# A change to a kernel

A Trainium2 kernel in raw Bass for eight cores. Each change is traced through the code before it is run; then its result is given, and at the end why.

## The inputs

From the reference program:

~~~python
kernel_name = 'mk_adaln_d2_jaxref_r8_e6a54d'
~~~

The reference program's inputs, by name, type and shape, before any split over the cores:

~~~text
L0_attn_x: float32 [8, 512, 128]
L0_attn_W_qkv: float32 [128, 384]
L0_attn_b_qkv: float32 [384]
L0_attn_W_out: float32 [128, 128]
L0_attn_b_out: float32 [128]
L0_ffn_gate_w: float32 [8, 128]
L0_ffn_rms_w: float32 [128]
L0_ffn_W1: float32 [8, 352, 128]
L0_ffn_W2: float32 [8, 352, 128]
L0_ffn_W3: float32 [8, 128, 352]
L0_c: float32 [8, 128]
L0_wmod: float32 [128, 768]
L1_attn_Wq: float32 [128, 128]
L1_attn_bq: float32 [128]
L1_attn_Wk: float32 [128, 128]
L1_attn_bk: float32 [128]
L1_attn_Wv: float32 [128, 1024]
L1_attn_bv: float32 [1024]
L1_attn_gamma: float32 [128]
L1_attn_beta: float32 [128]
L1_ffn_w_gate: float32 [352, 128]
L1_ffn_w_up: float32 [352, 128]
L1_ffn_w_down: float32 [128, 352]
L1_c: float32 [8, 128]
L1_wmod: float32 [128, 768]
~~~

## The kernel

This version passes the check below. Parts that the changes do not touch are left out, as marked.

~~~python
import math
from contextlib import ExitStack
import concourse.bass as bass
from concourse import mybir
F32 = mybir.dt.float32
F32R = mybir.dt.float32r
BF16 = mybir.dt.bfloat16
U32 = mybir.dt.uint32
ALU = mybir.AluOpType
ACT = mybir.ActivationFunctionType
AX = mybir.AxisListType
CORES = 8
P = 128
S, D = 512, 128
TB = S // P
E, DE = 8, 352
EH = E // 2
CH = [128, 128, 96]
# ... lines 19 to 36 stand in the diff
        self.keep = {"MC": 13 * BANK, "HT": 38 * BANK, "M": 4 * BANK, "KB": 2 * BANK, "K": 2 * BANK, "Q": BANK,
                     "S": [0] * self.tiles if causal else [2 * BANK, 0, 0, 0]}
        self.score_rows = [[(3, 0)], [(2, 0)], [(1, 0), (0, 256)]] if causal else [[(q, 0)] for q in reversed(range(TB))]
        self.score_tiles = [(n, i) for n in range(len(self.score_rows)) for i in range(self.per)]
        self.units = [[(0, 0)], [(1, 0)], [(2, 0), (3, 256)]] if causal else [[(k, 0)] for k in range(TB)]
        starts = [sum(self.width(v) for v in range(u)) for u in range(len(self.units))]
        self.starts, self.columns = starts, starts[-1] + self.width(len(self.units) - 1)
# ... lines 44 to 51 stand in the diff
        k, c = self.units[u][-1]
        return c + S - self.first_query(k)
    def tasks(self, early, between):
        order, behind, credit = list(early), [], 0.0
        given, cost = 1.2, {"T": 1.0, "PV": 0.5 if self.causal else 0.8, "OT": 1.0}
        def follow():
            nonlocal credit
            credit += given
            while behind and credit >= cost[behind[0][0]]:
                credit -= cost[behind[0][0]]
                order.append(behind.pop(0))
            credit = min(credit, given)
        last = len(self.score_tiles) - 1
        for s in range(self.tiles):
            for n, tile in enumerate(self.score_tiles):
                order.append(("S", s, *tile))
                if n == 1 and s:
                    order.append(("M", s - 1))
                follow()
                if n == 2 and s:
# ... lines 72 to 83 stand in the diff
        while rest:
            order += new[:2] + rest[:1]
            new, rest = new[2:], rest[1:]
        return order + new
    def second(self, s):
        heads = range(s * self.per, (s + 1) * self.per)
        g, full = heads[-1] // 4, heads[-1] % 4 == 3
        order = []
# ... lines 92 to 101 left out
class Slots:
    def __init__(self, banks, ready, read, kinds, layers):
        self.banks, self.count, self.ready, self.read, self.kinds = banks, len(read), ready, read, kinds
        tasks = [(layer, task) for layer, tasks in layers for task in tasks if task[0] in kinds]
        assert len(set(tasks)) == len(tasks)
        self.number = {task: n for n, task in enumerate(tasks)}
class Slot:
# ... lines 109 to 111 left out
        self.bank, self.read = self.slots.banks[:, which, :], self.slots.read[which]
    def wait_free(self, pe):
        wait(pe, self.read, self.n // self.slots.count)
    def made(self, instruction):
        instruction.then_inc(self.slots.ready, 1)
    def wait_ready(self, engine):
        engine.wait_ge(self.slots.ready, self.n + 1)
    def wait_read(self, engine):
        engine.wait_ge(self.read, self.n // self.slots.count + 1)
def columns(half):
# ... lines 122 to 125 left out
def wait_all(engine, waits):
    for semaphore, value in waits:
        engine.wait_ge(semaphore, value)
class Steps:
    def __init__(self, engine, semaphore):
        self.engine, self.semaphore, self.n = engine, semaphore, 0
# ... lines 132 to 137 left out
        self.nc, self.zeros, self.ready = nc, zeros, ready
    def keep(self, pe, bank, columns):
        pe.wait_ge(self.ready, 1)
        for first in range(0, columns, BANK):
            n = min(BANK, columns - first)
            self.nc.tensor.matmul(bank[:, 0:n], self.zeros[:, 0:P], self.zeros[:, 0:n], start=True, stop=True)
def spread(row, blocks=TB):
# ... lines 145 to 147 left out
        last = nc.vector.bn_stats(stats[:, t, :], source(t))
    steps.then(last)
    for t in blocks:
        last = nc.vector.bn_aggr(mv[:, t, :], stats[:, t, :])
# ... lines 152 to 154 left out
        last = nc.vector.tensor_scalar(out[:, t, :], source[:, t, :], mv[:, t, 0:1], rstd[:, t:t + 1],
                                       ALU.subtract, ALU.mult)
    return last
class Rstd:
# ... lines 159 to 162 left out
    def ask(self, variance, eps):
        self.asked += 1
        self.nc.vector.tensor_scalar(variance, variance, eps, None, ALU.add).then_inc(self.var_ready, 1)
# ... lines 166 to 177 left out
        last = nc.vector.scalar_tensor_tensor(out[:, t, :], source[:, t, :], mv[:, t, 0:1], mods[:, 1, :],
                                              ALU.subtract, ALU.mult)
# ... lines 180 to 182 left out
        last = nc.vector.scalar_tensor_tensor(out[:, t, :], out[:, t, :], rstd[:, t:t + 1], mods[:, 0, :],
                                              ALU.mult, ALU.add)
# ... lines 185 to 189 left out
class Quantizer:
    STEPS, SIZE = 8, 4
# ... lines 192 to 230 left out
class AttentionPhase:
    def __init__(self, nc, sb, sem, att, shared, w):
        self.nc, self.att, self.shared, self.w = nc, att, shared, w
        name = att.name
        self.stats = sb(f"{name}_stats", [P, TB, 6])
        self.mv = sb(f"{name}_mv", [P, TB, 2])
        self.rstd = sb(f"{name}_rstd", [P, TB])
        self.vaug = sb(f"{name}_vaug", [P, TB, att.heads, SPARE])
# ... lines 239 to 245 stand in the diff
    def transposed(self, h, u):
        att = self.att
        s, i = divmod(h, att.per)
        return (s * len(att.units) + u) * att.per + i
    def transposed_bank(self, n):
        banks, last = self.shared["banks"], self.transposed(self.att.heads - self.att.per, 0)
        if n < last + T_BANKS:
# ... lines 253 to 261 stand in the diff
        ident = sh["ident"]
        qs, hT, pt, pv = sh["qs"], sh["hT"], sh["pt"], sh["pv"]
        dk = att.dk
        if kind in self.KINDS:
            slot = self.slot(kind, *k)
            bank = slot.bank
            if kind == "HT":
                if k[0] == 0 and not att.causal:
                    sh["clock"].keep(pe, pv, att.keep["HT"])
                pe.wait_ge(sem["hn_ready"], k[0] + 1)
# ... lines 272 to 287 left out
            if kind == "M":
# ... lines 289 to 291 left out
                pe.wait_ge(sem["max_ready"], k[0] + 1)
            if kind == "OT":
                pe.wait_ge(sem["ot_ready"], sum(k) + 1)
            if kind == "P1":
                for g in range(att.groups):
                    self.slot("OT", g, *(k if len(att.halves(g)) > 1 else ())).wait_read(pe)
# ... lines 298 to 304 left out
        if kind in ("QB", "KB"):
            part = columns(k[0])
            last = nc.tensor.matmul(bank[:, part], w["wqk"][:, int(kind == "KB"), :], hT[:, part],
# ... lines 308 to 320 stand in the diff
                                        start=True, stop=True)
# ... lines 322 to 332 stand in the diff
                                        sh["identr"][:, :], start=True, stop=True)
        if kind == "T":
            h, u = k
            n = self.transposed(h, u)
            s = h // att.per
            if h % att.per == 0 and u == 0:
# ... lines 339 to 355 stand in the diff
            if kb == 0:
                self.slot("V", 0).wait_read(pe)
                wait_all(pe, w["vaug_ready"])
                wait(pe, sem["ot_ready"], g)
            u, c = att.place[kb]
            if att.causal:
                pe.wait_ge(sem["masked"], TB * g + kb + 1)
            else:
                pe.wait_ge(sem["p_ready"], self.transposed(4 * g + 3, u) + 1)
            first = att.first_query(kb)
# ... lines 366 to 390 left out
        if kind in self.KINDS:
            slot.made(last)
    def scalar(self, act, kind, *k):
        nc, att, sh, w, sem = self.nc, self.att, self.shared, self.w, self.sem
        if kind == "HT":
# ... lines 396 to 398 left out
            scale, bias = w["affine"]
            part = columns(k[0])
            nc.scalar.activation(sh["hT"][:, part], slot.bank[:, part], ACT.Identity, bias=bias, scale=scale)\
                .then_inc(slot.read, 1)
        if kind in ("QB", "KB"):
            side = int(kind == "KB")
# ... lines 405 to 407 left out
            bias = w["bqk"][:, side:side + 1]
            part = columns(k[0])
            nc.scalar.activation(sh["parts"][:, side, 0, part], slot.bank[:, part], ACT.Identity, bias=bias)\
                .then_inc(sem["high_ready"], 1)
        if kind == "Q":
            slot = self.slot(kind, *k)
# ... lines 414 to 425 stand in the diff
            g = h // 4
            act.wait_ge(sem["t_ready"], n + 1)
            if h % 4 == 0 and u == 0:
                wait(act, sem["pv_ready"], g - 1)
            width, start = att.width(u), att.starts[u]
            nc.scalar.activation(sh["pt"][:, g % 2, h % 4, start:start + width], self.transposed_bank(n)[0][:, 0:width],
                                 ACT.Exp)\
                .then_inc(sem["p_ready"], 1)
        if kind == "PV" and k[1] == TB - 1:
            g = k[0]
            act.wait_ge(sem["pv_ready"], g + 1)
            if g:
                self.slot("OT", g - 1).wait_ready(act)
            for half in att.halves(g):
                part = slice(att.blocks(*half)[0] * P, (att.blocks(*half)[-1] + 1) * P)
                nc.scalar.activation(sh["ot"][:, part], sh["pv"][:, part], ACT.Copy).then_inc(sem["ot_ready"], 1)
        if kind == "P1":
            slot = self.slot(kind, *k)
            slot.wait_ready(act)
            part = slice(att.blocks(*k)[0] * P, (att.blocks(*k)[-1] + 1) * P)
# ... lines 446 to 454 stand in the diff
        if kind in ("QB", "KB"):
            side = int(kind == "KB")
            dve.wait_ge(sem["high_ready"], len(HALVES) * (1 - side) + k[0] + 1)
            part = columns(k[0])
# ... lines 459 to 467 stand in the diff
                last = nc.vector.tensor_tensor(
                    self.vaug[:, t, :, 0:dk], bank[:, t * D:(t + 1) * D].rearrange("p (h d) -> p h d", d=dk),
                    w["bv"][:, :].rearrange("p (h d) -> p h d", d=dk), ALU.add)
            last.then_inc(slot.read, 1)
        if kind == "S":
# ... lines 473 to 480 stand in the diff
                                                          sh["mask"][:, S - keys:S], 1.0, LOWEST, ALU.add, ALU.max, top)
                else:
                    last = nc.vector.tensor_reduce(top, bank[:, c:c + keys], AX.X, ALU.max)
            last.then_inc(slot.read, 1)
        if kind == "MP":
# ... lines 486 to 492 stand in the diff
            dve.wait_ge(sem["max_chain"], s + 1)
            nc.vector.tensor_tensor(parts[:, :, :, 1], self.max[:, s, :, :], parts[:, :, :, 0].bitcast(F32),
                                    ALU.subtract).then_inc(sem["max_ready"], 1)
        if kind == "M":
            s = k[0]
            nc.vector.tensor_tensor(qs[:, s, :], qs[:, s, :].bitcast(F32), bank, ALU.add).then_inc(slot.read, 1)
        if kind == "OT":
            g = k[0]
            if att.causal:
                blocks = att.blocks(*k[1:])
                part = slice(blocks[0], blocks[-1] + 1)
# ... lines 504 to 510 left out
            if g:
                self.slot("OT", g - 1).wait_read(dve)
            nc.vector.reciprocal(r, o[:, :, :, dk]).then_inc(sem["rec_ready"], 1)
            dve.wait_ge(sem["rec_ready"], sum(k) + 1)
            nc.vector.tensor_tensor(dst.rearrange("p q (h d) -> p q h d", d=dk), o[:, :, :, 0:dk],
                                    r.unsqueeze(3).broadcast_to(list(r.shape) + [dk]), ALU.mult)\
                .then_inc(slot.read, 1)
        if kind == "P2":
            wait_all(dve, w["x_biased"])
            part = slice(att.blocks(*k)[0], att.blocks(*k)[-1] + 1)
            nc.vector.tensor_tensor(sh["X"][:, part, :], sh["X"][:, part, :],
                                    bank.rearrange("p (t d) -> p t d", t=TB)[:, part], ALU.add).then_inc(slot.read, 1)
    def gpsimd(self, pool, kind, *k):
        if kind == "T" and self.att.causal and k[0] % 4 == 3:
            att, (h, u) = self.att, k
            g = h // 4
            pool.wait_ge(self.sem["p_ready"], self.transposed(h, u) + 1)
            for kb, c in att.units[u]:
                start = att.starts[u] + c
                p = self.shared["pt"][:, g % 2, :, start:start + P]
                self.nc.gpsimd.affine_select(p, p, [[0, 4], [1, P]], ALU.is_ge, 0.0, base=0, channel_multiplier=-1)\
                    .then_inc(self.sem["masked"], 1)
class MoePhase:
    def __init__(self, nc, sb, sem, shared, w):
        self.nc, self.shared, self.w = nc, shared, w
        banks = shared["banks"]
# ... lines 537 to 549 left out
        self.hot = sb("moe_hot", [P, TB, 2, E])
# ... lines 551 to 553 left out
        self.sem = {n: sem(f"moe_{n}") for n in (
            "chain", "h_ready", "yn_ready", "yT_ready", "y_high_ready", "y_low_ready", "turned", "routed",
            "gap_ready", "half_ready", "gh_chain", "x_gh_ready", "ug_ready", "silu_ready", "hid_ready",
            "down_ready", "down_read")}
    def down_bank(self, e, t):
        return self.misc if e == E - 1 and t < TB // 2 else self.down
    def tensor(self, pe, fp4):
        nc, w, sem, ident = self.nc, self.w, self.sem, self.shared["ident"]
# ... lines 562 to 615 left out
        nc, w, sem = self.nc, self.w, self.sem
# ... lines 617 to 638 left out
        nc, w, sem, X = self.nc, self.w, self.sem, self.shared["X"]
# ... lines 640 to 716 left out
    def gpsimd(self, pool):
        nc, sem, X, mods = self.nc, self.sem, self.shared["X"], self.w["mods"]
        self.w["rstd"].gpsimd(pool, self.rstd[:, 0, :], self.mv[:, 0, :, 1])
        for half in HALVES:
            part = slice(half[0], half[-1] + 1)
# ... lines 722 to 730 left out
        self.nc, self.shared, self.w, self.bank = nc, shared, w, bank
        self.quantize = Quantizer(nc, lambda n, *a: sb("w4_" + n, *a), sem("w4_quantized"), 3 * D)
        self.turned, self.read = sem("w4_turned"), sem("w4_read")
# ... lines 734 to 737 left out
        for step in range(Quantizer.STEPS):
# ... lines 739 to 754 left out
        w, bank = self.w[self.NAMES[n]], self.bank
# ... lines 756 to 762 left out
class Fp4Phase:
    HB = 2
    def __init__(self, nc, sb, sem, shared, w, attention):
        self.nc, self.shared, self.w, self.attention = nc, shared, w, attention
        HB = self.HB
# ... lines 768 to 778 left out
        self.sem = {n: sem(f"f_{n}") for n in (
            "chain", "stored")}
    def slot(self, *task):
        return Slot(self.shared["slots"], "c", *task)
    def half(self, h):
        return range(self.HB * h, self.HB * (h + 1))
    def tensor(self, pe, kind, k, n=0):
        nc, w, sem, ident = self.nc, self.w, self.sem, self.shared["ident"]
        if kind not in ("XT", "GU", "GV", "TR", "DN"):
            return
        slot = self.slot(kind, k)
        bank = slot.bank
# ... lines 791 to 824 left out
    def scalar(self, act, kind, k, n=0):
        nc, sem = self.nc, self.sem
# ... lines 827 to 830 left out
        if kind not in ("XT", "GU", "TR"):
# ... lines 832 to 834 left out
        slot = self.slot(kind, k)
# ... lines 836 to 852 left out
    def norm(self, dve, k, n):
        nc, w, X, blocks = self.nc, self.w, self.shared["X"], self.half(k)
        part = slice(blocks[0], blocks[-1] + 1)
        attn, mods = self.shared["attn"][:, part, :], w["mods"]
        done = self.sem["chain"]
        if n == 0:
            self.attention.slot("OT", k).wait_read(dve)
# ... lines 860 to 880 left out
    def vector(self, dve, kind, k, n=0):
        nc, w, sem, X = self.nc, self.w, self.sem, self.shared["X"]
# ... lines 883 to 893 left out
        if kind == "GV":
# ... lines 895 to 897 left out
            nc.vector.tensor_tensor(self.hid[:, k, :], self.silu[:, k, :], slot.bank[:, 0:DE], ALU.mult)\
                .then_inc(slot.read, 1)
        if kind == "TR" and k == TB - 1:
# ... lines 901 to 905 left out
            nc.vector.tensor_copy(self.hidT[0:CH[2], k % 2, 2, :], src[0:CH[2], 2, :]).then_inc(slot.read, 1)
        if kind == "X":
            slot = self.slot("DN", k)
            part = slice(self.HB * k, self.HB * (k + 1))
            slot.wait_ready(dve)
            nc.vector.tensor_tensor(X[:, part, :], X[:, part, :],
                                    slot.bank[:, 0:self.HB * D].rearrange("p (t d) -> p t d", d=D), ALU.add)\
                .then_inc(slot.read, 1)
    def gpsimd(self, pool, kind, k, n=0):
        if kind == "F1" and n == 3:
            part = slice(self.HB * k, self.HB * (k + 1))
            self.w["rstd"].gpsimd(pool, self.rstd[:, part], self.mv[:, part, 1])
    def sync(self, sp, out):
        for k in range(TB // self.HB):
            self.slot("DN", k).wait_read(sp)
            part = slice(self.HB * k, self.HB * (k + 1))
            sp.dma_start(out.rearrange("(t p) d -> p t d", p=P)[:, part, :], self.shared["X"][:, part, :])\
                .then_inc(self.sem["stored"], 16)
        sp.wait_ge(self.sem["stored"], 16 * (TB // self.HB))
# ... lines 925 to 939 stand in the diff
    sized = Fp4Phase.NORM + Quantizer.SIZE
    c_tasks[at:at] = norm[0][:sized]
    at = len(c_tasks) - 1 - c_tasks[::-1].index(("T", L1.heads - 1, len(L1.units) - 1))
    c_tasks[at:at] = norm[0][sized:]
    at = c_tasks.index(("OT", 1))
    c_tasks[at:at] = [("XT", 0)]
    c_tasks += [("GU", 0), *norm[1][0:2], ("GV", 0), norm[1][2], ("GU", 1), norm[1][3], ("GV", 1)]
    first = [hidden[t][n] for n in range(Quantizer.STEPS) for t in range(2)]
    for step in norm[1][4:]:
# ... lines 949 to 954 left out
    with ExitStack() as ctx:
        def sb(n, shape, dt=F32):
            return ctx.enter_context(nc.sbuf_tensor(n, shape, dt))
        def sem(n):
            return ctx.enter_context(nc.semaphore(n))
        banks = ctx.enter_context(nc.psum_tensor("banks", [P, 8, BANK], F32))[:, :, :]
        layers = [("a", a_tasks), ("c", c_tasks)]
        slots = [Slots(banks[:, 0:S_BANKS, :], sem("scores_ready"), [sem(f"scores{n}_read") for n in range(S_BANKS)],
                       ("KB", "S", "GU", "GV", "TR"), layers),
                 Slots(banks[:, 6:8, :], sem("misc_ready"), [sem(f"misc{n}_read") for n in range(2)],
                       ("MC", "MOD", "HT", "QB", "Q", "K", "V", "M", "OT", "P1", "P2", "XT", "DN"), layers)]
        X = sb("X", [P, TB, D])
# ... lines 967 to 976 stand in the diff
        zeros_bf16 = sb("zeros_bf16", [P, BANK], BF16)
        clock = sh["clock"] = Clock(nc, zeros_bf16, sem("zeros_bf16_ready"))
        modcol = sb("modcol", [P, 2])
# ... lines 980 to 982 left out
        loaded = {n: sem(f"{n}_loaded") for n in
# ... lines 984 to 994 left out
                    "places": sb(f"{n}_places", [P, 2, 2, P], F32R), "q_rows": sb(f"{n}_q_rows", [P, 4]),
                    "wv": sb(f"{n}_wv", [P, D]), "bv": sb(f"{n}_bv", [P, D])}
        a, c = layer_weights("a"), layer_weights("c")
        a["wo"], a["bo"] = sb("a_wo", [P, D]), sb("a_bo", [P, D])
        c["gamma"], c["beta"] = sb("c_gamma", [P, 1]), sb("c_beta", [P, 1])
# ... lines 1000 to 1007 stand in the diff
        with ExitStack() as until_moe:
            def msb(n, shape, dt=F32):
                return until_moe.enter_context(nc.sbuf_tensor(n, shape, dt))
            m = {"raw": msb("w12_raw", [P, 2, EH * DE]), "high": msb("w12_high", [P, 2, E * DE], F32R),
                 "low": msb("w12_low", [P, 2, E * DE], F32R), "w3": msb("w3", [P, 3, E, D])}
            with ExitStack() as first:
                def fsb(n, shape, dt=F32):
                    return first.enter_context(nc.sbuf_tensor(n, shape, dt))
                a_pt = fsb("a_pt", [P, 2, 4, L0.columns])
                A = AttentionPhase(nc, fsb, sem, L0, dict(sh, pt=a_pt), a)
# ... lines 1018 to 1024 stand in the diff
                moe = MoePhase(nc, ssb, sem, sh, m)
                f["wg_raw"], f["wu_raw"], f["wd_raw"] = (
                    ssb("wg_raw", [P, 3 * D]), ssb("wu_raw", [P, 3 * D]), ssb("wd_raw", [P, DE]))
                wv_wide, bv_wide = ssb("wv_wide", [P, 8 * D]), ssb("bv_wide", [P, 8 * D])
                c_places_raw = ssb("c_places_raw", [P, 2, 2, P])
                fp4_weights = Fp4Weights(nc, ssb, sem, sh, f, moe.misc)
        C.shared["pt"] = sb("c_pt", [P, 2, 4, L1.columns])
        fp4 = Fp4Phase(nc, sb, sem, sh, f, C)
# ... lines 1033 to 1046 stand in the diff
                 affine=(c["gamma"][:, 0:1], c["beta"][:, 0:1]), affine_ready=[(loaded["c_second"], 16 * C_SECOND)])
        m.update(small, mods=mods[:, 1], small_loaded=loaded["small"], SMALL=SMALL, low_ready=ready["low"],
                 w3_scaled=ready["w3"])
        f.update(raw_loaded=loaded["raw"], fp4_ready=fp4_weights.read, wd_scaled=ready["wd"], mods=mods[:, 3],
                 )
        column = lambda v: v.rearrange("(p a) -> p a", a=1)
        row = lambda v: v.rearrange("(a n) -> a n", a=1).broadcast_to([P, v.shape[0]])
# ... lines 1054 to 1062 left out
        block = ctx.enter_context(nc.Block())
        @block.sync
        def _(sp):
            sp.dma_start(X[:, :, :], i["x"].rearrange("(t p) d -> p t d", p=P)).then_inc(loaded["x"], 16)
            for dst, src in ((sh["ident"][:, :], i["ident"]), (a["wqk"][:, :, :], i["a_wqk"]),
# ... lines 1068 to 1074 stand in the diff
                             (a["wo"][:, :], i["W_out"]), (a["bo"][:, :], row(i["b_out"]))):
                sp.dma_start(dst, src).then_inc(loaded["second"], 16)
            for n, src in enumerate(("W1T", "W2T")):
                sp.dma_start(m["raw"][:, n, :], i[src][:, 0:EH * DE]).then_inc(loaded["w12_first"], 16)
            for k in range(3):
                sp.dma_start(m["w3"][0:CH[k], k, :, :], i["W3T"][k * P:k * P + CH[k]]).then_inc(loaded["w3"], 16)
            for dst, src in ((small["router"][:, :], i["routerT"]), (small["rms"][:, :], column(i["rms_w"])),
# ... lines 1082 to 1088 stand in the diff
                    sp.wait_ge(ready["low"], EH)
                    for n, src in enumerate(("W1T", "W2T")):
                        sp.dma_start(m["raw"][:, n, :], i[src][:, EH * DE:]).then_inc(loaded["w12_second"], 16)
            x_updated.wait_read(sp)
            sp.wait_ge(ready["raw_zeros"], 2)
            for n, src in (("wg_raw", i["w_gate"]), ("wu_raw", i["w_up"])):
                for k in range(3):
                    sp.dma_start(f[n][0:CH[k], k * D:(k + 1) * D], src[k * P:k * P + CH[k], :])\
                        .then_inc(loaded["raw"], 16)
            sp.dma_start(f["wd_raw"][:, :], i["w_down"]).then_inc(loaded["raw"], 16)
            for dst, src in ((wv_wide[:, :], i["Wv"]), (bv_wide[:, :], row(i["bv"])),
                             (c_places_raw[:, :, :, :], i["c_places"]), (c["beta"][:, :], column(i["beta"])),
                             (c["gamma"][:, :], column(i["gamma"]))):
                sp.dma_start(dst, src).then_inc(loaded["c_second"], 16)
            fp4.sync(sp, out)
        @block.gpsimd
        def _(pool):
            def zeros(n, phase):
                dk = phase.att.dk
                nc.gpsimd.memset(phase.maxparts[:, :, :, :].bitcast(F32), 0.0).then_inc(ready[f"{n}_zeros"], 1)
                nc.gpsimd.memset(phase.vaug[:, :, :, dk + 1:SPARE], 0.0).then_inc(ready[f"{n}_zeros"], 1)
                nc.gpsimd.memset(phase.vaug[:, :, :, dk], 1.0).then_inc(ready[f"{n}_zeros"], 1)
# ... lines 1111 to 1118 left out
            nc.gpsimd.memset(sh["mask"][:, 0:S - P], 0.0).then_inc(ready["mask_zeros"], 1)
            zeros("a", A)
            rstd.gpsimd(pool, A.rstd[:, :], A.mv[:, :, 1])
            for kind, *k in a_tasks:
                if kind == "GATES":
                    for n in range(4):
                        Slot(slots, "a", "MOD", n).wait_read(pool)
                    rows = mods[0:1, :, :, :]
                    scales, gates = rows[:, :, 1, :], rows[:, :, 2, :]
                    steps = Steps(pool, mod_chain)
                    nc.gpsimd.tensor_scalar(scales, scales, 1.0, None, ALU.add).then_inc(ready["modrows"], 1)
# ... lines 1130 to 1138 left out
                    pool.dma_start(mods[:, :, :, :].rearrange("p n k d -> p (n k d)"), row(modrows_dram))\
                        .then_inc(loaded["mods"], 16)
                if kind == "WO":
                    pool.wait_ge(loaded["mods"], 16)
                    pool.wait_ge(loaded["second"], 16 * SECOND)
# ... lines 1144 to 1147 left out
                    pool.wait_ge(A.sem["hn_ready"], len(HALVES))
# ... lines 1149 to 1154 left out
                elif kind == "W3":
                    pool.wait_ge(loaded["w3"], 48)
# ... lines 1157 to 1170 left out
            nc.gpsimd.tensor_copy(c["places"][:, :, :, :], c_places_raw[:, :, :, :]).then_inc(ready["c_places"], 1)
            ones = sh["ident"][:, :].rearrange("p (t a c) -> p a t c", t=2, a=2)
# ... lines 1173 to 1186 left out
            for half in HALVES:
                part = slice(half[0], half[-1] + 1)
# ... lines 1189 to 1193 left out
        def _(dve):
# ... lines 1195 to 1212 left out
                    nc.vector.tensor_copy(a["places"][:, :, :, :], places_raw).then_inc(ready["a_places"], 1)
# ... lines 1214 to 1230 left out
            for half, n in zip(HALVES, asked):
                rstd.wait(dve, n)
                normalize(nc, hn, hn, C.mv, C.rstd, half).then_inc(C.sem["hn_ready"], 1)
# ... lines 1234 to 1238 left out
        def _(act):
            def high(act, e):
                act.wait_ge(loaded["w12_second" if e >= EH else "w12_first"], 32)
# ... lines 1242 to 1244 left out
            for dst, src in ((cT[:, 0, :], i["c0T"]), (cT[:, 1, :], i["c1T"])):
                act.dma_start(dst, src).then_inc(loaded["c"], 16)
            for n in range(2):
                act.dma_start(wmod[:, n, :], i[f"wmod{n}"]).then_inc(loaded[f"wmod{n}"], 16)
            act.wait_ge(loaded["c"], 32)
# ... lines 1250 to 1252 left out
            for kind, *k in a_tasks:
                if kind == "HT":
                    Slot(slots, "a", "MC", 0).wait_read(act)
                if kind == "HIGH":
                    high(act, *k)
                elif kind == "MOD":
                    slot = Slot(slots, "a", kind, *k)
                    slot.wait_ready(act)
                    nc.scalar.activation(mods[0:1, k[0], :, :].rearrange("p k d -> p (k d)"), slot.bank[0:1, 0:3 * D],
                                         ACT.Copy).then_inc(slot.read, 1)
# ... lines 1263 to 1272 left out
        def _(pe):
            for kind, *k in a_tasks:
                if kind in ("MC", "MOD"):
                    slot = Slot(slots, "a", kind, *k)
                    slot.wait_free(pe)
                    if kind == "MC":
                        clock.keep(pe, sh["pv"], L0.keep["MC"])
                        pe.wait_ge(ready["silu"], 1)
                        pe.wait_ge(loaded["wmod0"], 16)
# ... lines 1282 to 1284 left out
                    else:
                        n, half = divmod(k[0], 2)
                        if n:
                            pe.wait_ge(loaded["wmod1"], 16)
# ... lines 1289 to 1291 left out
                else:
                    if kind == "V":
                        pe.wait_ge(loaded["second"], 16 * SECOND)
# ... lines 1295 to 1298 left out
def kernel(**inputs):
    import ml_dtypes
    import numpy as np
    import concourse.bacc as bacc
# ... lines 1303 to 1308 stand in the diff
            for n, part in enumerate(parts):
# ... lines 1310 to 1316 stand in the diff
            for h in range(att.heads):
                slope = np.float32(2.0 ** (-0.5 * (h + 1)))
# ... lines 1319 to 1340 stand in the diff
    later = np.triu(np.full((P, P), -1e30, np.float32), 1)
# ... lines 1342 to 1354 stand in the diff
        "iota": lay(np.broadcast_to(np.arange(E, dtype=np.float32), (P, E))),
        "mask": later,
    }
    cores = [dict(arrays, x=lay(x["L0_attn_x"][n]), c0T=lay(x["L0_c"][n:n + 1].T), c1T=lay(x["L1_c"][n:n + 1].T))
# ... lines 1359 to 1367 left out
~~~

## The check

Each version is built for the chip and then run in the instruction-level simulator with its race detector on. The run must end, and the outputs must be finite and agree with the reference within bounds. A version can fail by a data race, a semaphore race, a deadlock, NaN or inf, wrong values, a read of memory that it has not written, or a refusal by the build. The simulator fills memory that was never written with NaN and refuses most reads of bytes that still belong to an earlier tile. The race detector takes semaphore waits and drains, with what follows from them, as order. Queue order serves between TensorE's matmuls and transposes, except in the row-tile case below; on another engine it does not order a compute instruction's write after an earlier compute instruction's read, whatever the distance. It also counts as data races, when nothing orders them, two engines on one PSUM bank and 32-partition quadrant, reads included; two matmuls from different row tiles of one tiling mode into one bank and quadrant; and two Pool instructions in which different Q7 cores both read or both write the same 16 partitions, the cores being counted from each operand's start partition. A wait on an engine's compute instruction covers its earlier compute instructions. Most reads of SBUF or PSUM bytes last written under another tensor's name are refused, padding included.

## Change 1, to the kernel above

~~~diff
--- before.py
+++ after.py
@@ -19,18 +19,21 @@
 FP4 = 16
 SPARE = 32
 BANDS = 3
+CONSTS = TB * BANDS + 3
+HEAD_KEYS = 12
 HALVES = (range(0, TB // 2), range(TB // 2, TB))
 BANK = 512
 S_BANKS, T_BANKS = 3, 2
 RING = S_BANKS + T_BANKS
-SUMS = 2 * S_BANKS
 class Attention:
     def __init__(self, name, heads, causal):
         self.name, self.heads, self.causal = name, heads, causal
         self.dk = D // heads
         self.rows = 2 + 3 * self.dk + (2 if causal else 0)
-        self.block = 32 if self.rows <= 32 else 64
-        self.per = P // self.block
+        self.block = 28 if causal else 64
+        self.per = 4 if causal else 2
+        assert self.rows <= self.block
+        self.used = self.per * self.block
         self.tiles = heads // self.per
         self.groups = heads // 4
         self.scale = 1.0 / math.sqrt(self.dk)
@@ -44,8 +47,9 @@
         self.place = {k: (u, starts[u] + c) for u, unit in enumerate(self.units) for k, c in unit}
     def keys(self, q):
         return P * (q + 1) if self.causal else S
-    def masked_score(self, s, i, q):
-        return s * TB * self.per + (self.per * (TB - 1 - q) + i if q > 1 else 2 * self.per + 2 * i + 1 - q)
+    def sums(self, q):
+        first = sum(self.keys(p) for p in range(q))
+        return slice(first, first + self.keys(q))
     def first_query(self, k):
         return P * k if self.causal else 0
     def width(self, u):
@@ -72,12 +76,14 @@
                     behind = self.merge(behind, self.second(s - 1))
                 if n == 2 and s and s + 1 < self.tiles:
                     order.append(("Q", s + 1))
-                if n == last and s + 2 < self.tiles:
-                    order.append(("K", s + 2))
+                if s and s + 1 < self.tiles:
+                    order += self.keys_made(s + 1, n - last // 2)
                 order += between.get((s, n), [])
             order.append(("MP", s))
         order.append(("M", self.tiles - 1))
         return order + self.merge(behind, self.second(self.tiles - 1))
+    def keys_made(self, s, step):
+        return [("K", s)] * (step == 0) + [("KE", s, step)] * (step in range(self.per))
     def merge(self, behind, new):
         n = max([0] + [n + 1 for n, x in enumerate(behind) if x[0] == "T"])
         order, rest = behind[:n], behind[n:]
@@ -239,7 +245,7 @@
         self.maxparts = shared["maxparts"]
         self.max = sb(f"{name}_negmax", [P, att.tiles, TB, att.per])
         self.sem = {n: sem(f"{name}_{n}") for n in (
-            "masked", "hn_ready", "high_ready", "max_chain", "max_ready", "t_ready", "p_ready",
+            "masked", "keys_ready", "hn_ready", "high_ready", "max_chain", "max_ready", "t_ready", "p_ready",
             "pv_ready", "ot_ready", "rec_ready")}
     def slot(self, *task):
         return Slot(self.shared["slots"], self.att.name, *task)
@@ -253,9 +259,8 @@
             return banks[:, S_BANKS + n % T_BANKS, :], n + 1 - T_BANKS
         j = (n - last) % RING
         return banks[:, S_BANKS + (last + j) % T_BANKS if j < T_BANKS else j - T_BANKS, :], n + 1 - RING
-    def head_rows(self, h):
-        first = h % self.att.per * self.att.block
-        return slice(first, first + self.att.rows)
+    def head_keys(self, h):
+        return self.shared["head_keys"][:, h % HEAD_KEYS, :]
     KINDS = ("HT", "QB", "KB", "Q", "K", "V", "S", "M", "OT", "P1", "P2")
     def tensor(self, pe, kind, *k):
         nc, att, sh, w, sem = self.nc, self.att, self.shared, self.w, self.sem
@@ -308,13 +313,13 @@
                                     start=True, stop=True)
         if kind in ("Q", "K"):
             side, rows = int(kind == "K"), slice(32 * k[0], 32 * (k[0] + 1))
-            bands = att.causal and kind == "Q"
+            consts = att.causal
             for part in range(2):
                 last = nc.tensor.matmul(bank, w["places"][rows, side, part, :], sh["parts"][rows, side, part, :],
-                                        start=part == 0, stop=part == 1 and not bands)
-            if bands:
-                rows = slice(rows.start, rows.start + BANDS)
-                last = nc.tensor.matmul(bank, sh["bands"][rows, 0:P], sh["bands"][rows, P:P + S], start=False, stop=True)
+                                        start=part == 0, stop=part == 1 and not consts)
+            if consts:
+                last = nc.tensor.matmul(bank, sh["consts"][:, side, 0:P], sh["consts"][:, side, P:P + S],
+                                        start=False, stop=True)
         if kind == "V":
             for t in range(TB):
                 last = nc.tensor.matmul(bank[:, t * D:(t + 1) * D], hT[:, t * P:(t + 1) * P], w["wv"][:, :],
@@ -322,11 +327,14 @@
         if kind == "S":
             s, n, i = k
             self.slot("Q", s).wait_read(pe)
-            self.slot("K", s).wait_read(pe)
-            rows = self.head_rows(i)
+            h = s * att.per + i
+            if i == att.per - 1:
+                self.slot("K", s).wait_read(pe)
+            else:
+                pe.wait_ge(sem["keys_ready"], s * (att.per - 1) + i + 1)
             for q, c in att.score_rows[n]:
-                last = nc.tensor.matmul(bank[:, c:c + att.keys(q)], qs[rows, s, q * P:(q + 1) * P],
-                                        sh["ks"][rows, s, 0:att.keys(q)], start=True, stop=True)
+                last = nc.tensor.matmul(bank[:, c:c + att.keys(q)], qs[:, s, q * P:(q + 1) * P],
+                                        self.head_keys(h)[:, 0:att.keys(q)], start=True, stop=True)
         if kind == "M":
             for q in range(TB):
                 last = nc.tensor.matmul(bank[:, q * P:(q + 1) * P], self.maxparts[:, k[0] % 2, q, :],
@@ -339,17 +347,10 @@
                 self.slot("M", s).wait_read(pe)
             bank, before = self.transposed_bank(n)
             wait(pe, sem["p_ready"], before)
-            rows = self.head_rows(h)
             for kb, c in att.units[u]:
                 first = att.first_query(kb)
-                if att.causal:
-                    banded = slice(rows.start, rows.stop + BANDS)
-                    last = nc.tensor.matmul(bank[:, c:c + P], sh["ks"][banded, s, kb * P:(kb + 1) * P],
-                                            qs[banded, s, first:first + P], start=True, stop=True)
-                    first, c = first + P, c + P
-                if first < S:
-                    last = nc.tensor.matmul(bank[:, c:c + S - first], sh["ks"][rows, s, kb * P:(kb + 1) * P],
-                                            qs[rows, s, first:S], start=True, stop=True)
+                last = nc.tensor.matmul(bank[:, c:c + S - first], self.head_keys(h)[:, kb * P:(kb + 1) * P],
+                                        qs[:, s, first:S], start=True, stop=True)
             last.then_inc(sem["t_ready"], 1)
         if kind == "PV":
             g, kb = k
@@ -414,12 +415,20 @@
             slot.wait_ready(act)
             nc.scalar.activation(sh["qs"][:, k[0], :], slot.bank, ACT.Identity, bias=w["q_rows"][:, k[0]:k[0] + 1])\
                 .then_inc(slot.read, 1)
-        if kind == "K" and not att.causal:
-            slot = self.slot(kind, *k)
-            slot.wait_ready(act)
-            wait_all(act, w["k_rows_ready"])
-            nc.scalar.activation(sh["ks"][:, k[0], :], slot.bank, ACT.Identity, bias=w["k_rows"])\
-                .then_inc(slot.read, 1)
+        if kind == "KE":
+            s, i = k
+            slot, h = self.slot("K", s), s * att.per + i
+            if h >= HEAD_KEYS:
+                act.wait_ge(sem["t_ready"], self.transposed(h - HEAD_KEYS, len(att.units) - 1) + 1)
+            if i == 0:
+                slot.wait_ready(act)
+                wait_all(act, w["hot_ready"])
+            out, hot = self.head_keys(h), w["hot"][:, i:i + 1]
+            if att.causal:
+                last = nc.scalar.activation(out, slot.bank, ACT.Copy, scale=hot)
+            else:
+                last = nc.scalar.activation(out, slot.bank, ACT.Identity, bias=w["k_rows"][:, i:i + 1], scale=hot)
+            last.then_inc(slot.read if i == att.per - 1 else sem["keys_ready"], 1)
         if kind == "T":
             h, u = k
             n = self.transposed(h, u)
@@ -446,9 +455,9 @@
             nc.scalar.activation(sh["hT"][:, part], slot.bank[:, part], ACT.Copy).then_inc(slot.read, 1)
     def vector(self, dve, kind, *k):
         nc, att, sh, w, sem = self.nc, self.att, self.shared, self.w, self.sem
-        qs, ks = sh["qs"], sh["ks"]
+        qs = sh["qs"]
         dk = att.dk
-        if kind in ("QB", "KB", "V", "S", "M", "OT", "P2") or kind == "K" and att.causal:
+        if kind in ("QB", "KB", "V", "S", "M", "OT", "P2"):
             slot = self.slot(kind, *k)
             bank = slot.bank
             slot.wait_ready(dve)
@@ -459,9 +468,6 @@
             nc.vector.scalar_tensor_tensor(sh["parts"][:, side, 1, part], bank[:, part], w["bqk"][:, side:side + 1],
                                            sh["parts"][:, side, 0, part].bitcast(F32), ALU.add, ALU.subtract)\
                 .then_inc(slot.read, 1)
-        if kind == "K" and att.causal:
-            wait_all(dve, w["k_rows_ready"])
-            nc.vector.tensor_tensor(ks[:, k[0], :], bank, w["k_rows"], ALU.add).then_inc(slot.read, 1)
         if kind == "V":
             wait_all(dve, w["bv_ready"])
             for t in range(TB):
@@ -473,8 +479,8 @@
             s, n, i = k
             for q, c in att.score_rows[n]:
                 keys, top = att.keys(q), self.max[:, s, q, i:i + 1]
-                sums = sh["sums"][:, att.masked_score(s, i, q) % SUMS, 0:keys]
                 if att.causal:
+                    sums = sh["sums"][:, (s * att.per + i) % 2, att.sums(q)]
                     if (s, n, i) == (0, 0, 0):
                         wait_all(dve, w["mask_ready"])
                     last = nc.vector.tensor_tensor_reduce(sums, bank[:, c:c + keys],
@@ -486,7 +492,7 @@
             s = k[0]
             for tile in att.score_tiles:
                 self.slot("S", s, *tile).wait_read(dve)
-            parts = self.maxparts[:, s % 2, :, :].rearrange("p q (h r) -> p q h r", h=4)[:, :, 0:4:4 // att.per, :]
+            parts = self.maxparts[:, s % 2, :, 0:att.used].rearrange("p q (h r) -> p q h r", h=att.per)
             if s == 0:
                 wait_all(dve, w["maxparts_ready"])
             nc.vector.tensor_copy(parts[:, :, :, 0], self.max[:, s, :, :]).then_inc(sem["max_chain"], 1)
@@ -925,15 +931,17 @@
 def adaln_two_layers(nc, i, out):
     L0, L1 = Attention("a", 16, True), Attention("c", 8, False)
     early = [("HT", 0), ("HT", 1), ("KB", 0), ("KB", 1), ("QB", 0), ("QB", 1), ("K", 0)]
+    a_keys, c_keys = ([("KE", 0, i) for i in range(att.per)] for att in (L0, L1))
     between = {
-        (0, 1): [("Q", 1), ("HIGH", 0), ("LOW", 0)], (0, 2): [("K", 1)],
-        (0, 3): [("MOD", 1), ("HIGH", 1), ("LOW", 1)], (0, 5): [("MOD", 2), ("HIGH", 2), ("LOW", 2)],
+        (0, 1): [("Q", 1), ("HIGH", 0), ("LOW", 0)], (0, 2): [("K", 1), ("KE", 1, 0), ("KE", 1, 1)],
+        (0, 3): [("KE", 1, 2), ("KE", 1, 3), ("MOD", 1), ("HIGH", 1), ("LOW", 1)], (0, 5): [("MOD", 2), ("HIGH", 2), ("LOW", 2)],
         (0, 7): [("MOD", 3), ("HIGH", 3), ("LOW", 3)], (0, 9): [("V", 0)], (0, 10): [("GATES", 0)], (2, 1): [("WO", 0)],
         (2, 4): [("W3", 0, 0)], (2, 7): [("W3", 0, 1)], (2, 10): [("W3", 1, 0)],
         (3, 1): [("W3", 1, 1)], (3, 4): [("W3", 2, 0)], (3, 7): [("W3", 2, 1)]}
-    a_tasks = L0.tasks([("MC", 0)] + early + [("Q", 0), ("MOD", 0)], between)
+    a_tasks = L0.tasks([("MC", 0)] + early + [("Q", 0)] + a_keys + [("MOD", 0)], between)
     a_tasks += [("P1", 0), ("P1", 1), ("P2", 0), ("P2", 1)]
-    c_tasks = L1.tasks(early + [("Q", 0)], {(0, 1): [("K", 1), ("Q", 1)], (0, 4): [("V", 0)]})
+    c_tasks = L1.tasks(early + [("Q", 0)] + c_keys,
+                       {(0, 1): [("K", 1), ("KE", 1, 0), ("KE", 1, 1), ("Q", 1)], (0, 4): [("V", 0)]})
     norm = [[("F1", k, n) for n in range(Fp4Phase.NORM + Quantizer.STEPS)] for k in range(2)]
     hidden = [[("FQ", t, n) for n in range(Quantizer.STEPS)] for t in range(TB)]
     at = c_tasks.index(("M", L1.tiles - 1)) + 1
@@ -967,10 +975,10 @@
         sh = {
             "slots": slots, "banks": banks, "pv": banks[:, 5, :], "X": X,
             "ident": sb("ident", [P, P]), "identr": sb("identr", [P, P], F32R),
-            "mask": sb("mask", [P, S]), "bands": sb("bands", [P, P + S], BF16), "sums": sb("sums", [P, SUMS, S], BF16),
+            "mask": sb("mask", [P, S]), "consts": sb("consts", [CONSTS, 2, P + S], BF16), "sums": sb("sums", [P, 2, L0.columns], BF16),
             "hn": sb("hn", [P, TB, D]), "hT": sb("hT", [P, S]),
             "parts": sb("parts", [P, 2, 2, S], F32R), "maxparts": sb("maxparts", [P, 2, TB, P], F32R),
-            "qs": sb("qs", [P, 4, S], F32R), "ks": sb("ks", [P, 4, S], F32R),
+            "qs": sb("qs", [P, 4, S], F32R), "head_keys": sb("head_keys", [P, HEAD_KEYS, S], F32R),
             "ot": sb("ot", [P, S]), "rec": sb("rec", [P, 16]), "attn": sb("attn", [P, TB, D]),
         }
         power = sb("power", [P, TB])
@@ -1000,8 +1008,9 @@
         c["heads"] = sb("c_heads", [P, 8, 2, 2, L1.dk + 1])
         sign = c["heads"][0:1, :, :, :, :].rearrange("p r a t c -> p (r a t c)")[:, 0:4 * D]\
             .rearrange("p (n d) -> p n d", n=4)
-        c_ones = sb("c_ones", [P, 1])
-        c["k_rows"] = c_ones[:, 0:1]
+        a["hot"] = sb("a_hot", [P, L0.per])
+        c_hot = sb("c_hot", [P, 2, L1.per])
+        c["hot"], c["k_rows"] = c_hot[:, 0, :], c_hot[:, 1, :]
         f = {"wg": sb("wgT", [P, DE]), "wu": sb("wuT", [P, DE]), "wd": sb("wdT", [P, 3, D])}
         small = {"router": sb("router", [P, E]), "rms": sb("rms", [P, 1]), "iota": sb("iota", [P, E])}
         C = AttentionPhase(nc, sb, sem, L1, dict(sh), c)
@@ -1018,7 +1027,6 @@
                 spare = a_pt[:, 1, :, :].rearrange("p h c -> p (h c)")
                 wmod = spare[:, 0:12 * D].rearrange("p (k c) -> p k c", k=2)
                 places_raw = spare[:, 12 * D:12 * D + 4 * P].rearrange("p (k n c) -> p k n c", k=2, n=2)
-                a["k_rows"] = fsb("a_k_rows", [P, S])[:, :]
             with ExitStack() as second:
                 def ssb(n, shape, dt=F32):
                     return second.enter_context(nc.sbuf_tensor(n, shape, dt))
@@ -1033,14 +1041,14 @@
         FIRST, PLACES, SECOND, SMALL, RAW, C_FIRST, C_SECOND = 3, 5, 4, 3, 7, 4, 5
         a.update(ident_ready=[(loaded["first"], 16 * FIRST)], qk_ready=[(ready["a_scaled"], 2)],
                  places_ready=[(ready["a_places"], 1), (loaded["places"], 16 * PLACES)],
-                 k_rows_ready=[(loaded["places"], 16 * PLACES)],
+                 hot_ready=[(loaded["places"], 16 * PLACES)],
                  v_ready=[(loaded["second"], 16 * SECOND)], bv_ready=[(loaded["second"], 16 * SECOND)],
                  mask_ready=[(loaded["places"], 16 * PLACES), (ready["mask_zeros"], 1)],
                  vaug_ready=[(ready["a_zeros"], 3)], maxparts_ready=[(ready["a_zeros"], 3)],
                  out_ready=[(ready["wo"], 1)], x_biased=[(ready["x_biased"], 1)],
                  affine=(modcol[:, 1:2], modcol[:, 0:1]), affine_ready=[])
         c.update(ident_ready=[], qk_ready=[(ready["c_scaled"], 2)], places_ready=[(ready["c_places"], 1)],
-                 k_rows_ready=[(loaded["c_first"], 16 * C_FIRST)],
+                 hot_ready=[(loaded["c_first"], 16 * C_FIRST)],
                  v_ready=[(ready["fold"], 2)], bv_ready=[(ready["fold"], 2)],
                  heads_ready=[(ready["c_heads"], 4)],
                  vaug_ready=[(ready["c_zeros"], 3)], maxparts_ready=[(ready["c_zeros"], 3)],
@@ -1068,7 +1076,7 @@
                              (a["bqk"][:, :], i["a_bqk"])):
                 sp.dma_start(dst, src).then_inc(loaded["first"], 16)
             for dst, src in ((places_raw, i["a_places"]), (a["q_rows"][:, :], i["a_q_rows"]),
-                             (a["k_rows"], i["a_k_rows"]), (sh["bands"][:, :], i["a_bands"]),
+                             (a["hot"][:, :], i["a_hot"]), (sh["consts"][:, :, :], i["a_consts"]),
                              (sh["mask"][:, S - P:S], i["mask"])):
                 sp.dma_start(dst, src).then_inc(loaded["places"], 16)
             for dst, src in ((a["wv"][:, :], i["a_wv"]), (a["bv"][:, :], row(i["a_bv"])),
@@ -1082,7 +1090,7 @@
                              (small["iota"][:, :], i["iota"])):
                 sp.dma_start(dst, src).then_inc(loaded["small"], 16)
             for dst, src in ((c["wqk"][:, :, :], i["c_wqk"]), (c["bqk"][:, :], i["c_bqk"]),
-                             (c["q_rows"][:, :], i["c_q_rows"]), (c_ones[:, :], i["c_ones"])):
+                             (c["q_rows"][:, :], i["c_q_rows"]), (c_hot[:, :, :], i["c_hot"])):
                 sp.dma_start(dst, src).then_inc(loaded["c_first"], 16)
             for kind, *k in a_tasks:
                 if kind == "LOW" and k[0] == EH - 1:
@@ -1303,6 +1311,8 @@
     from concourse.bass_utils import run_bass_kernel_spmd
     x = {k: np.asarray(v) for k, v in inputs.items()}
     lay = np.ascontiguousarray
+    def pad(v, axis=0):
+        return np.concatenate([v, np.zeros([P - n if a == axis else n for a, n in enumerate(v.shape)], v.dtype)], axis)
     def places(att):
         out = np.zeros((att.tiles, att.per, att.dk, 2, 2, att.per, att.block), np.float32)
         for side, parts in enumerate(((0, 0, 1), (0, 1, 0))):
@@ -1310,7 +1320,7 @@
                 for head in range(att.per):
                     for j in range(att.dk):
                         out[:, head, j, side, part, head, 2 + n * att.dk + j] = 1.0
-        return out.reshape(P, 2, 2, P)
+        return pad(out.reshape(P, 2, 2, att.used), 3)
     def query_rows(att):
         out = np.zeros((att.per, att.block, att.tiles), np.float32)
         if att.causal:
@@ -1319,22 +1329,32 @@
                 mantissa, exponent = math.frexp(slope)
                 high = math.ldexp(round(mantissa * 2 ** 12), exponent - 12)
                 out[h % att.per, att.rows - 2:att.rows, h // att.per] = high, slope - high
-        return out.reshape(P, att.tiles)
-    def key_rows(att, tokens):
-        out = np.zeros((att.per, att.block, tokens), np.float32)
-        out[:, 0:2] = 1.0
-        if att.causal:
-            out[:, att.rows - 2:att.rows] = np.arange(tokens)
-            for j in range(BANDS):
-                out[:, att.rows + j] = np.arange(tokens) % P // 32 == j + 1
-        return out.reshape(P, tokens)
-    def bands(att):
-        out = np.zeros((att.tiles, P // att.tiles, P + S), np.float32)
-        for j in range(BANDS):
-            for i in range(att.per):
-                out[:, j, i * att.block + att.rows + j] = 1.0
-            out[:, j, P:] = np.where(np.arange(S) % P // 32 <= j, -1e30, 0.0)
-        return out.reshape(P, P + S).astype(ml_dtypes.bfloat16)
+        return pad(out.reshape(att.used, att.tiles))
+    def hot(att):
+        out = np.zeros((att.per, att.block, att.per), np.float32)
+        for i in range(att.per):
+            out[i, :, i] = 1.0
+        out = out.reshape(att.used, att.per)
+        return np.concatenate([out, np.ones((P - att.used, att.per), np.float32)])
+    def ones(att):
+        out = np.zeros((att.per, att.block, att.per), np.float32)
+        for i in range(att.per):
+            out[i, 0:2, i] = 1.0
+        return out.reshape(P, att.per)
+    def consts(att):
+        rows = np.zeros((CONSTS, 2, P), np.float32)
+        values = np.zeros((CONSTS, 2, S), np.float32)
+        at, part = np.arange(S), np.arange(S) % P // 32
+        for n in range(TB * BANDS):
+            kb, j = divmod(n, BANDS)
+            rows[n, :, att.used + n] = 1.0
+            values[n, 0] = np.where((at // P == kb) & (part <= j), -1e30, 0.0)
+            values[n, 1] = (at // P == kb) & (part == j + 1)
+        for first in range(0, att.used, att.block):
+            rows[-3, 1, first:first + 2] = 1.0
+            rows[-2:, 1, first + att.rows - 2:first + att.rows] = 1.0
+        values[-3, 1], values[-2, 1], values[-1, 1] = 1.0, at % 256, at // 256 * 256
+        return np.concatenate([rows, values], 2).astype(ml_dtypes.bfloat16)
     def pair(queries, keys):
         return lay(np.stack([queries, keys], -2 if queries.ndim == 2 else -1))
     L0, L1 = Attention("a", 16, True), Attention("c", 8, False)
@@ -1342,13 +1362,13 @@
     W, b = x["L0_attn_W_qkv"], x["L0_attn_b_qkv"]
     arrays = {
         "a_wqk": pair(W[:, 0:D], W[:, D:2 * D]), "a_bqk": pair(b[0:D], b[D:2 * D]),
-        "a_places": places(L0), "a_q_rows": query_rows(L0), "a_k_rows": key_rows(L0, S), "a_bands": bands(L0),
+        "a_places": places(L0), "a_q_rows": query_rows(L0), "a_hot": hot(L0), "a_consts": consts(L0),
         "a_wv": lay(W[:, 2 * D:]), "a_bv": lay(b[2 * D:]), "W_out": x["L0_attn_W_out"], "b_out": x["L0_attn_b_out"],
         "routerT": lay(x["L0_ffn_gate_w"].T), "rms_w": x["L0_ffn_rms_w"],
         "W1T": lay(x["L0_ffn_W1"].reshape(E * DE, D).T), "W2T": lay(x["L0_ffn_W2"].reshape(E * DE, D).T),
         "W3T": lay(x["L0_ffn_W3"].transpose(2, 0, 1)), "wmod0": x["L0_wmod"], "wmod1": x["L1_wmod"],
         "c_wqk": pair(x["L1_attn_Wq"], x["L1_attn_Wk"]), "c_bqk": pair(x["L1_attn_bq"], x["L1_attn_bk"]),
-        "c_places": places(L1), "c_q_rows": query_rows(L1), "c_ones": key_rows(L1, 1),
+        "c_places": places(L1), "c_q_rows": query_rows(L1), "c_hot": lay(np.stack([hot(L1), ones(L1)], 1)),
         "Wv": x["L1_attn_Wv"], "bv": x["L1_attn_bv"], "gamma": x["L1_attn_gamma"], "beta": x["L1_attn_beta"],
         "w_gate": x["L1_ffn_w_gate"], "w_up": x["L1_ffn_w_up"], "w_down": x["L1_ffn_w_down"],
         "ident": np.eye(P, dtype=np.float32),
~~~

### Trace

1. The hunks, in diff order.
 - Constants: `CONSTS` = 4*3+3 = 15 and `HEAD_KEYS` = 12 are new; `SUMS` (6) goes.
 - `Attention`: `block` is 28 (a) or 64 (c), `per` 4 or 2, `used` 112 or 128. `sums(q)` replaces `masked_score`.
 - `tasks`: K(s+1) is made during s, with new `KE` tasks.
 - `keys_ready` semaphore and `head_keys` buffer replace `head_rows` and `ks`.
 - `tensor`: Q and K end with a `consts` matmul; S and T use all 128 rows.
 - `scalar`: `KE` on ACT writes `head_keys`. `vector`: K is dropped, `sums` is re-indexed, and the `maxparts` view uses 0:112.
 - Task lists, buffers, loads and host arrays follow.

2. Shapes. For a: dk = 8, rows = 2+24+2 = 28 and used = 112. Consts columns run from 112 to 112+11 = 123, below 128. `sums(q)` gives 0:128, 128:384, 384:768 and 768:1280. `L0.columns` = 512+384+384 = 1280. The bounds hold. For c: rows = 50, within 64.

3. Task order. For a, `last` = 11, so K comes at n=5 with KE 0, then KE 1, 2, 3 at n=6, 7, 8. s=1 makes K2 and s=2 makes K3; K0 is in `early` and K1 in `between`. For c, `last` = 7, so K and KE 0 come at n=3 and KE 1 at n=4. Every head gets one KE. `keys_ready` rises by per-1 for each s, and S waits for `s*(per-1)+i+1`, so s=1, i=2 needs 6, the sixth increment. The last head uses the K slot's read. The counts agree.

4. Can the K slot, now held across four steps, block the two misc banks? At the start K0 and Q0 are followed by the KEs, and MOD0 waits on K0's read; ACT needs no later PE work before that. For K1, no other misc task stands between K1 and KE 1,3. For K2 and K3, M is placed at n=1 and Q at n=2, outside n=5..8. Only an OT from the queue can fall inside, and a second misc task would be needed to block PE. `second` is partly left out, but one group per s makes two OTs in three steps unlikely. No cycle is shown.

5. Reuse of `head_keys`. Head 12 overwrites head 0's entry after `t_ready >= transposed(0, 2) + 1` = 9. T(0,2) is number 8. The S matmuls of head 0 precede it on PE, where a wait on an instruction covers its earlier ones. In the list the s=0 T tasks start in s=1 at n=3, and 1.2 credits a step give about 12 of them by n=11, ahead of KE(3,0). In c the heads are 0..7, and waiting for K's matmul covers all of a's T reads. This closes.

6. The accumulation in Q and K. The first two matmuls take `rows = slice(32 * k[0], 32 * (k[0] + 1))`. The third is `sh["consts"][:, side, 0:P]` from a tensor of `[CONSTS, 2, P + S]`, that is partitions 0..14. At k[0]=0 all three start at partition 0. At k[0]=1 the first two contract partitions 32..63, row tile 32, and the third contracts 0..14, row tile 0. Are these different row tiles of one mode? The Trainium skill's tensor engine page says the row position follows the operands' start partition and that K=32 slices land in distinct row groups. A contraction of 15 rows fits the same 32-row size. Both write all 128 output partitions of one misc bank, with no wait between them. The skill's PSUM page states that two TensorE writes from different row tiles of one mode into one bank and quadrant collide, and queue order does not serve there. The removed code read `slice(rows.start, rows.start + BANDS)`, which stayed in the same row tile. This race recurs for Q and K at s = 1, 2, 3.

7. `sums` reuse on DVE. It is written as the elementwise output for `(s*4+i) % 2`, `att.sums(q)`. In row 0 the tiles n=0..3 are i=0..3 with q=3, so n=0 and n=2 both write half 0, columns 768:1280. What orders them? DVE waits for score 2's ready, and PE issued score 2 after the read of the score slot three tasks earlier, so score 0's completion is not covered. Distance three would be covered. The removed indexing used 6 entries; in the last row a tile has two scores, so reuse came exactly three tiles later. The new distance is two. Queue order on DVE is not stated to be completion order for a write after a write, so this is a second possible unordered pair. Whether the detector counts it is not certain.

8. KE operands. ACT reads PSUM in fp32 and writes F32R in SBUF, with `scale` a [P,1] operand. Copy is given only a scale, Identity a bias and a scale. `hot_ready` waits for the load of `a_hot` (5 DMAs, `PLACES` = 5) or `c_hot` (4, `C_FIRST` = 4). The counts match. `hot` is 1 for rows 112..127, so the band rows survive in every head's keys.

9. Values. Query column 112+n holds -1e30 where the query block is kb and part <= j, and the key row holds 1 where the key block is kb and part is j+1. In a T block the product masks the later 32-key bands for earlier queries, as the old bands did. S now includes them too, on entries the causal mask covers anyway; -1e30 plus -1e30 stays finite. Positions split into `at % 256` and 0 or 256 are exact in bf16. Position row -3 gives the ones. For a, `maxparts` columns 112..127 stay zero from `zeros`. M is added into `qs` with nothing in the band rows.

10. Space. `ks` 8192 becomes 24576 bytes, `sums` 6144 becomes 5120, the constants grow from 1280 to 2560, and 2048 goes from `a_k_rows`. The full total cannot be formed from the printed lines.

11. Weighing. Step 6 occurs on every schedule from the first Q or K with s=1, since adjacent PE matmuls in different row tiles share a bank with no wait. Step 7 may be reported even earlier, with the same kind of failure. A space refusal remains possible but has no support in the lines. The forecast is a data race.

Verdict before the run: it fails with a data race (chance of passing: 14 in 100).

### Result

The version failed with a data race.

~~~text
PsumBankConflict: PSUM bank conflict (core 0): PE WRITE(banks) and the earlier PE WRITE(banks) both use PSUM bank 6, partitions 0-31, and nothing orders them: the earlier instruction is PE instruction #39 and engine PE is only synchronized with PE instructions through #34. PSUM collision: two Tensor Engine matmuls from different row tiles (stationary operands at SBUF partitions 32 and 0, tiling mode 32x128) write the same PSUM bank quadrant (partitions 0-127 and 0-127) without ordering. The PE array runs different row tiles of one tiling mode concurrently; on trn2 this is NRT error 1004 (PSUM_COLLISION) at 4 or more fp32 columns per matmul and silently wrong sums at 1-2 columns.
Prior Instruction I-1566 :  PE Matmult out=[dt.float32@banks_set+3072:[[4096, 128], [1, 512]]] in=[dt.float32r@parts_set+66048:[[2048, 32], [1, 512]], dt.float32r@a_places_set+16512:[[512, 32], [1, 128]]] start_tensor_calc=False stop_tensor_calc=False tile_size=(32, 128) tile_position=(32, 0) 
Current Instruction I-1567 :  PE Matmult out=[dt.float32@banks_set+3072:[[4096, 128], [1, 512]]] in=[dt.bfloat16@consts_set+128:[[1280, 15], [1, 512]], dt.bfloat16@consts_set:[[1280, 15], [1, 128]]] start_tensor_calc=False stop_tensor_calc=True tile_size=(32, 128) tile_position=(0, 0)  update:S[misc_ready]++1
~~~

## Trying a fix

Step 6 found it: I-1566 is the `part` 1 matmul of ("Q", 1) at partition 32, I-1567 the `consts` matmul at 0, both into bank 6. The constants need a copy in each row tile. Step 7's unordered `sums` reuse, not reached yet, is mended too.

~~~diff
--- before.py
+++ after.py
@@ -48,7 +48,4 @@
     def keys(self, q):
         return P * (q + 1) if self.causal else S
-    def sums(self, q):
-        first = sum(self.keys(p) for p in range(q))
-        return slice(first, first + self.keys(q))
     def first_query(self, k):
         return P * k if self.causal else 0
@@ -319,5 +316,6 @@
                                         start=part == 0, stop=part == 1 and not consts)
             if consts:
-                last = nc.tensor.matmul(bank, sh["consts"][:, side, 0:P], sh["consts"][:, side, P:P + S],
+                rows = slice(rows.start, rows.start + CONSTS)
+                last = nc.tensor.matmul(bank, sh["consts"][rows, side, 0:P], sh["consts"][rows, side, P:P + S],
                                         start=False, stop=True)
         if kind == "V":
@@ -481,5 +479,5 @@
                 keys, top = att.keys(q), self.max[:, s, q, i:i + 1]
                 if att.causal:
-                    sums = sh["sums"][:, (s * att.per + i) % 2, att.sums(q)]
+                    sums = sh["sums"][:, att.score_tiles.index((n, i)) % S_BANKS, c:c + keys]
                     if (s, n, i) == (0, 0, 0):
                         wait_all(dve, w["mask_ready"])
@@ -976,5 +974,5 @@
             "slots": slots, "banks": banks, "pv": banks[:, 5, :], "X": X,
             "ident": sb("ident", [P, P]), "identr": sb("identr", [P, P], F32R),
-            "mask": sb("mask", [P, S]), "consts": sb("consts", [CONSTS, 2, P + S], BF16), "sums": sb("sums", [P, 2, L0.columns], BF16),
+            "mask": sb("mask", [P, S]), "consts": sb("consts", [P, 2, P + S], BF16), "sums": sb("sums", [P, S_BANKS, S], BF16),
             "hn": sb("hn", [P, TB, D]), "hT": sb("hT", [P, S]),
             "parts": sb("parts", [P, 2, 2, S], F32R), "maxparts": sb("maxparts", [P, 2, TB, P], F32R),
@@ -1355,5 +1353,7 @@
             rows[-2:, 1, first + att.rows - 2:first + att.rows] = 1.0
         values[-3, 1], values[-2, 1], values[-1, 1] = 1.0, at % 256, at // 256 * 256
-        return np.concatenate([rows, values], 2).astype(ml_dtypes.bfloat16)
+        out = np.zeros((att.tiles, P // att.tiles, 2, P + S), np.float32)
+        out[:, 0:CONSTS] = np.concatenate([rows, values], 2)
+        return out.reshape(P, 2, P + S).astype(ml_dtypes.bfloat16)
     def pair(queries, keys):
         return lay(np.stack([queries, keys], -2 if queries.ndim == 2 else -1))
~~~

All three matmuls of a Q or K now start at partition 32*s, so they share a row tile and queue order serves. The constants keep their 2560 bytes per partition; `sums` falls from 5120 to 3072. Its entries repeat after three score tiles, where the score slot's read wait orders them; 12 tiles per s keep that across s. Load counts stay the same. The remaining risk is a fault past the early stop, in the `KE` order or the values. Chance of passing: 74 in 100.

The patched version passed the check.

The pass confirms that equal row tiles cure the reported collision, with no wait added; the patched version was not run on a chip. The patch keeps the change except for two layouts: the single 15-row copy of the constants becomes one copy per row tile, and the packed `sums` becomes `S_BANKS` entries of `S` columns. No run had the constants hunks without the `sums` hunk, so the pass does not show that it was needed. The printed lines show no other place to mend.

## Why change 1 failed

The deciding rule is in the message and on the Trainium skill's PSUM page: different row tiles of one tiling mode may not write one bank and quadrant unordered. The removed code kept to it with `slice(rows.start, rows.start + BANDS)`, which stayed in the row tile of its neighbours.

A chip would be harmed: the page measured error 1004 at 4 or more fp32 columns, and here there are 512.

The trace in hindsight. The forecast of a data race was right, and step 6 decided it.

Step 11 is false in "Step 7 may be reported even earlier". `(0, 1): [("Q", 1), ...` puts Q(1) before score tile n=2 in the PE queue, and the DVE write of n=2 waits for that score. So the colliding matmul is issued first.

Step 7's recount holds: reuse at distance two, with the score slots ordering only distance three. No run shows whether the check counts it. The patched version reuses an entry at distance three, which the slots order.

Step 4's "unlikely" was a guess resting on `second`, partly left out. The patched version keeps the same task order and ended, which settles the doubt on K-slot deadlock in the check. The doubt on space is settled by the failing version itself, which was built and reached the simulator; the patched version's `sums` is smaller, 3072 bytes per partition against 5120.

To carry over. When one matmul of an accumulation group gets a new operand, compare its start partition and row count with its neighbours' for every loop index; a short operand fixed at partition 0 matches a moving 32-row slice only at index 0. The same holds for matmuls of two groups: different row tiles of one tiling mode may write one bank and quadrant only when a wait or an explicit drain orders them.
